# A change to a kernel

A Trainium2 kernel in Tile. Each change is traced through the code before it is run; then its result is given, and at the end why.

## The inputs

From the reference program:

~~~python
kernel_name = 'mk_macaron_d2_jaxref_r8_5292e3'
~~~

The reference program's inputs, by name, type and shape:

~~~text
L0_attn_x: float32 [2, 512, 512]
L0_attn_norm_w: float32 [512]
L0_attn_in_proj_w: float32 [18560, 512]
L0_attn_conv_w: float32 [10240, 4]
L0_attn_conv_b: float32 [10240]
L0_attn_dt_bias: float32 [128]
L0_attn_A_log: float32 [128]
L0_attn_Dp: float32 [128]
L0_attn_gnorm_w: float32 [8192]
L0_attn_out_proj_w: float32 [512, 8192]
L0_ffn_w1: int32 [5504, 64]
L0_ffn_s1: float32 [11008]
L0_ffn_w2: int32 [5504, 64]
L0_ffn_s2: float32 [11008]
L0_ffn_w3: int32 [5504, 64]
L0_ffn_s3: float32 [11008]
L1_attn_Wq: float32 [512, 512]
L1_attn_Wk: float32 [128, 512]
L1_attn_Wv: float32 [128, 512]
L1_attn_Wo: float32 [512, 512]
L1_ffn_Wq: float32 [64, 512]
L1_ffn_Wr: float32 [48, 64]
L1_ffn_aux_keys: float32 [128, 64]
L1_ffn_aux_values: float32 [128, 512]
L1_ffn_Wvd: float32 [32, 512]
L1_ffn_Wvu: float32 [512, 32]
L1_ffn_Wu1: float32 [128, 512]
L1_ffn_bu1: float32 [128]
L1_ffn_Wu2: float32 [1, 128]
L1_ffn_bu2: float32 [1]
L1_ffn_gate_w1: float32 []
L1_ffn_gate_bias: float32 []
L1_ffn_log_rel: float32 [128]
~~~

## The kernel

This version passes the check below. Parts that the changes do not touch are left out, as marked.

~~~python
from contextlib import ExitStack, contextmanager
import numpy as np
import concourse.bacc as bacc
import concourse.bass as bass
import concourse.tile as tile
from concourse import mybir
from concourse.bass_utils import run_bass_kernel_spmd as run_spmd
F32 = mybir.dt.float32
BF16 = mybir.dt.bfloat16
F32R = mybir.dt.float32r
I32 = mybir.dt.int32
AF = mybir.ActivationFunctionType
ALU = mybir.AluOpType
AX = mybir.AxisListType
P = 128
NB, S, D = 2, 512, 512
NT = NB * S // P
NC = S // P
KD = D // P
# ... lines 20 to 22 left out
def hidden_tiles():
    kinds = [list(range(i, HID // 32, 4)) for i in range(4)]
    tiles = [(k[4 * i : 4 * i + 4], [(n, 0, P)]) for n, k in enumerate(kinds) for i in range(2)]
    for n in range(3):
        rest = kinds[n][8:]
        if n < 2:
            tiles.append((rest + kinds[3][8 + n : 9 + n], [(n, 0, 96), (3, 96, P)]))
        else:
            tiles.append((rest + [HID // 32], [(n, 0, P)]))
    return tiles
HIDDEN = hidden_tiles()
NH, HP, NG = 128, 64, 8
PAIRS = NH // NG // 2
NPT = NH // 2
OT_HID, OT_B, OT_C, OT_DT = NPT, 2 * NPT, 2 * NPT + NG, 2 * NPT + 2 * NG
AH, AKV, HD = 32, 8, 16
BOT, RDIM, NSLOT, VB = 64, 48, 128, 32
BIG = 1e30
class Step:
    def __init__(self, g, b, q):
        self.g, self.b, self.q = g, b, q
        self.ct = g * PAIRS + q
        self.h0 = 2 * self.ct
        self.n = f"{self.ct}_{b}"
# ... lines 47 to 52 stand in the diff
        nc = self.nc
        self.const = ctx.enter_context(tc.tile_pool(name="const", bufs=1))
        self.xpool = ctx.enter_context(tc.tile_pool(name="xpool", bufs=1))
        self.dram = ctx.enter_context(
            tc.tile_pool(name="scratch", bufs=1, space=bass.MemoryType.DRAM)
        )
        masks = self.const.tile([P, 4, P], F32, name="masks")
        nc.sync.dma_start(out=masks, in_=a["masks"])
        self.ident = masks[:, 0, :]
        self.upper = masks[:, 1, :]
        self.below = masks[:, 2, :]
        self.ones = masks[:, 3, :]
        self.eps = self.const.tile([P, 2], F32, name="eps")
        nc.vector.memset(self.eps[:, 0:1], EPS)
        nc.vector.memset(self.eps[:, 1:2], 4.0 * EPS)
        self.npool = ctx.enter_context(tc.tile_pool(name="npool", bufs=1))
        self.x = [
            self.xpool.tile([P, D], F32, name=f"x{t}", tag=f"x{t}") for t in range(NT)
        ]
        self.normed = None
        self.load(0)
# ... lines 74 to 77 left out
    def ssm_const(self):
        with (
            self.tc.tile_pool(name="ssm_const", bufs=1) as pool,
            self.tc.tile_pool(name="early", bufs=1) as self.early,
        ):
            self.sc = pool
            self.small = pool.tile([P, 80 * 5 + 2 * NPT + KD], F32, name="small")
            self.later = pool.tile([P, S], F32, name="later")
            self.bias = pool.tile([P, 2, NH], F32, name="bias")
            yield
    @contextmanager
    def weights(self, name, w, w2):
        with (
            self.tc.tile_pool(name=f"w_{name}", bufs=w) as self.wpool,
            self.tc.tile_pool(name=f"w2_{name}", bufs=w2) as self.w2pool,
# ... lines 93 to 95 left out
    def banks(self, name, **tags):
        with ExitStack() as ctx:
            self.psum = {
                tag: ctx.enter_context(
                    self.tc.tile_pool(name=f"{name}_{tag}", bufs=n, space=bass.MemoryType.PSUM)
                )
                for tag, n in tags.items()
            }
            yield
    def ps(self, tag, shape, name):
        if tag not in self.psum:
            tag = "s"
        return self.psum[tag].tile(shape, F32, tag=tag, name=name)
    def w(self, src, name):
        t = self.wpool.tile([P, KD, P], F32, tag="w", name=name)
        self.nc.sync.dma_start(out=t, in_=src)
        return t
    def w2(self, src, name):
# ... lines 114 to 128 stand in the diff
            nc.vector.bn_aggr(out=mv[:, t, :], in_=st)
        def root(t, to):
            nc.scalar.activation(
                rstd[:, t:to], mv[:, t:to, 1], AF.Sqrt, bias=self.eps[:, 0:1]
            )
        def centre(t):
            r = rstd[:, t : t + 1]
            h = pool.tile([P, D], F32, tag="h", name=f"h_{tag}{t}", bufs=3)
            nc.vector.tensor_scalar(
                out=h, in0=self.x[t], scalar1=mv[:, t, 0:1], scalar2=r,
                op0=ALU.subtract, op1=ALU.mult,
            )
            done[t] = h if each is None else each(t, h)
        def start(t):
            stats(t)
            root(t, t + 1)
            r = rstd[:, t : t + 1]
            nc.vector.reciprocal(r, r)
            centre(t)
        def over(t, to):
            nc.vector.reciprocal(rstd[:, t:to], rstd[:, t:to])
        self.norm_steps = stats, root, over, centre
        def turn(t, bank="tr"):
            h = done.pop(t)
            pt = self.ps(bank, [P, KD, P], f"hps_{tag}{t}")
# ... lines 154 to 159 stand in the diff
            else:
                nc.vector.tensor_tensor(
                    out=dst, in0=pt, in1=gain.unsqueeze(2).to_broadcast([P, KD, P]), op=ALU.mult
                )
        return hT, start, turn
    def norm(self, tag, each=None, gain=None):
        hT, start, turn = self.norm_parts(tag, each, gain)
# ... lines 167 to 186 stand in the diff
            self.nc.vector.tensor_scalar(
                out=out,
                in0=in_,
                scalar1=28,
                scalar2=28,
                op0=ALU.logical_shift_left,
                op1=ALU.arith_shift_right,
            )
        else:
            self.nc.vector.tensor_scalar(
                out=out, in0=in_, scalar1=4, scalar2=None, op0=ALU.arith_shift_right
            )
    def unpack_in(self, pool, which, ht):
# ... lines 200 to 203 left out
        sc = pool.tile([P, KD, P], F32, tag="sc", name=f"sc{which}_{ht}", bufs=3)
        for half in range(2):
            rows = slice(half * 64, half * 64 + 64)
            nc.sync.dma_start(out=wi[rows], in_=q)
            nc.sync.dma_start(out=sc[rows], in_=s[half].partition_broadcast(64))
        wt = self.wpool.tile([P, KD, P], F32, tag="w", name=f"w{which}_{ht}")
        for half in range(2):
            rows = slice(half * 64, half * 64 + 64)
            self.nibble(wi[rows], wi[rows], half == 1)
        nc.vector.tensor_tensor(out=wt, in0=wi, in1=sc, op=ALU.mult)
        return wt
    def unpack_out(self, pool, ht):
        nc = self.nc
        wi = pool.tile([P, D], I32, tag="wi", name=f"wi2_{ht}", bufs=3)
        sc = pool.tile([P, D], F32, tag="sc", name=f"sc2_{ht}", bufs=3)
        nc.sync.dma_start(out=wi, in_=self.a["q2"][ht])
        for qd in range(4):
            rows = slice(qd * 32, qd * 32 + 32)
            nc.sync.dma_start(
                out=sc[rows], in_=self.a["s2"][ht, qd].partition_broadcast(32)
# ... lines 224 to 230 left out
        wt = self.w2pool.tile([P, D], F32, tag="w2", name=f"w2_{ht}")
        nc.vector.tensor_tensor(out=wt, in0=wi, in1=sc, op=ALU.mult)
        return wt
    def ffn_norm(self, n):
        hT, _, turn = self.norm_parts(f"f{n}")
        return hT, self.norm_steps, turn
    def ffn(self, n, then=None, during=None):
# ... lines 238 to 242 left out
        def weight(which, ht):
            if first:
                t = (
                    self.unpack_out(pool, ht)
                    if which == 2
                    else self.unpack_in(pool, which, ht)
                )
                keep = self.dram.tile(
                    list(t.shape), F32, name=f"keep{which}_{ht}", tag=f"k{which}_{ht}"
                )
                keeps.append((keep, t))
                self.kept[which, ht] = keep
                return t
            load = self.w2 if which == 2 else self.w
            return load(self.kept[which, ht], f"wk{which}_{ht}")
# ... lines 258 to 263 left out
        def product(dst, w, x, start=True, stop=True):
            for k in range(2):
                nc.tensor.matmul(
                    dst, lhsT=w[:, k, :], rhs=x[:, k, :],
                    start=start and k == 0, stop=stop and k == 1, skip_group_check=True,
                )
        def sums(ht):
# ... lines 271 to 284 left out
        def banks(b, *tags):
            return tuple(self.ps(tag, [P, S], f"f{i}{n}_{b}") for i, tag in enumerate(tags))
# ... lines 287 to 292 left out
        def gated(g, a):
            th = self.early.tile([P, S], F32, tag="th", name="th", bufs=2)
# ... lines 295 to 298 left out
        def begin(ht):
            w1, w3, s, u = ws[ht]
            g = act[ht]
            x, r2, r7 = st[ht] = tuple(
                self.ps(tag, [P, S], f"f{tag}{n}_{ht}") for tag in ("mm", "dd", "y")
# ... lines 304 to 310 left out
        def middle(ht):
            w1, w3, s, v = ws[ht]
            x, r2, r7 = st[ht]
# ... lines 314 to 332 left out
        with tc.tile_pool(name=f"ffn{n}", bufs=2) as pool, self.in_order():
# ... lines 334 to 345 left out
            hT, steps, turn = self.normed or self.ffn_norm(n)
            stats, root, over, centre = steps
# ... lines 348 to 410 left out
            parts = then() if then is not None else None
            if parts is not None:
                hT, start, turn = parts
            for t in range(NT):
                b, c = divmod(t, NC)
                po = self.ps("mm", [P, D], f"fo{n}_{t}")
                for ht in range(NHT):
                    nc.tensor.matmul(
                        po, lhsT=act[ht][:, b, c * P : (c + 1) * P], rhs=w2[ht],
# ... lines 420 to 432 left out
    def in_order(self):
        E = mybir.EngineType
        return self.tc.manual_schedule(engines={E.PE, E.DVE, E.Activation, E.Pool})
    def ssm(self, hT, start, turn):
        tc, nc = self.tc, self.nc
        self.hT, self.turn = hT, turn
# ... lines 439 to 448 left out
    def ssm_norm(self):
# ... lines 450 to 460 left out
        def each(t, h):
# ... lines 462 to 470 left out
    def dt_z(self, b):
        nc, (z, e, o) = self.nc, self.zeo
        bs = slice(b * NC, (b + 1) * NC)
        pz = self.ps("y", [P, NC, NH], f"pz{b}")
# ... lines 475 to 488 left out
    def dt_log(self, b):
        nc = self.nc
        bs = slice(b * NC, (b + 1) * NC)
# ... lines 492 to 497 left out
    def dt_rest(self, b):
        nc = self.nc
        bs = slice(b * NC, (b + 1) * NC)
# ... lines 501 to 511 left out
    def decay(self, b, name, tag):
        nc = self.nc
        bs = slice(b * NC, (b + 1) * NC)
# ... lines 515 to 521 left out
    def row(self, b, i, tag):
# ... lines 523 to 525 left out
        pt = self.ps(tag, [P, NC, P], f"rt{i}_{b}")
# ... lines 527 to 583 left out
    def first_tap(self, p, ct, name):
        w = self.convw[:, ct, :]
        acc = self.early.tile([P, S], F32, tag="acc", name=f"acc_{name}", bufs=2)
        self.nc.scalar.activation(acc, p, AF.Identity, bias=w[:, 4:5], scale=w[:, 3:4])
        return p, w, acc, name
    def conv_taps(self, p, w, acc, name):
# ... lines 590 to 594 left out
        th = self.early.tile([P, S], F32, tag="th", name=f"th_{name}", bufs=2)
# ... lines 596 to 613 left out
            sh["th" + name] = self.conv_taps(*c)
# ... lines 615 to 622 left out
    def group_bt(self, g, b):
        nc, sh = self.nc, self.sh[g, b]
        pt = self.ps("tr", [P, NC, P], f"bt{g}_{b}")
# ... lines 626 to 629 left out
    def group_cb(self, g, b):
        nc, sh = self.nc, self.sh[g, b]
        pc = self.ps("tr", [P, NC, P], f"cb{g}_{b}")
        for c in range(NC):
            cs = slice(c * P, (c + 1) * P)
# ... lines 635 to 669 left out
            self.po = [self.ps("po", [P, D], f"po{p2.n}_{c}") for c in range(NC)]
# ... lines 671 to 675 left out
    def period(self, n):
        nc, sp, a = self.nc, self.sp, self.a
        at = lambda i: self.steps[i] if 0 <= i < len(self.steps) else None
# ... lines 679 to 748 left out
        for one in late:
# ... lines 750 to 752 left out
        if p2 is not None:
            if n != len(self.steps):
                self.gather(p2)
            if p2.q == PAIRS - 1:
                pr = self.ps("tr", [P, NC], f"pr{p2.n}")
# ... lines 758 to 772 left out
        if cur is not None:
            if n > 0:
                nc.scalar.activation(cur.M[1], cur.M[1], AF.Exp)
            th = self.conv_taps(*conv)
# ... lines 777 to 789 left out
        elif p2 is not None and p2.q == PAIRS - 1:
            for half in range(2):
                add = self.early.tile([P, 2, D], F32, tag="ez"[half], name=f"add{p2.n}_{half}", bufs=1)
# ... lines 793 to 797 left out
        if p1 is not None:
            py = self.ps("y", [P, S], f"py{p1.n}")
            for c in range(NC):
                cs = slice(c * P, (c + 1) * P)
                for i in range(2):
                    ch = slice(i * HP, (i + 1) * HP)
                    nc.tensor.matmul(
                        py[ch, cs], lhsT=hc[:, c, ch],
# ... lines 806 to 808 left out
            for c in range(1, NC):
                cs = slice(c * P, (c + 1) * P)
                for i in range(2):
                    ch = slice(i * HP, (i + 1) * HP)
                    nc.tensor.matmul(
                        py[ch, cs], lhsT=st[:, c - 1, ch],
                        rhs=p1.Cs[:, i, cs.start - P : cs.stop - P],
# ... lines 816 to 818 left out
            nc.vector.scalar_tensor_tensor(
                out=p1.yg, in0=p1.hid, scalar=self.skip[:, p1.ct : p1.ct + 1], in1=py,
                op0=ALU.mult, op1=ALU.add,
# ... lines 822 to 826 left out
            else:
                sq = sp.tile([P, S], F32, tag="sq", name=f"sq{p1.n}", bufs=1)
                nc.scalar.activation(sq, p1.yg, AF.Square)
                nc.gpsimd.tensor_tensor(out=self.ssum, in0=self.ssum, in1=sq, op=ALU.add)
# ... lines 831 to 835 left out
        for one in late:
            one[2]()
        if n == len(self.steps):
            centre(2)
            turn(0)
            turn(1, "mm")
            centre(3)
        elif n == len(self.steps) + 1:
            self.normed[2](2, "dd")
            self.normed[2](3, "mm")
        elif n >= len(self.steps) - NC:
            if n == len(self.steps) - NC:
                self.normed = self.ffn_norm(1)
            self.normed[1][0](n - len(self.steps) + NC)
        self.setup_later(n)
        if cur is not None:
            if n:
                cur.pg = self.project(self.gw[cur.ct], b, f"pg{cur.n}")
            cur.pt = self.ps("tr", [P, NC, P], f"ht{cur.n}")
            for c in range(NC):
                nc.tensor.transpose(
# ... lines 857 to 862 stand in the diff
            ("m_wq", [P, KD, BOT]), ("m_wr", [BOT, RDIM]), ("m_keys", [BOT, NSLOT]),
# ... lines 864 to 870 stand in the diff
        sc = m["sc"] = pool.tile([P, 3], F32, name="m_sc")
        nc.sync.dma_start(out=sc, in_=a["m_sc"].partition_broadcast(P))
        nc.vector.tensor_scalar(out=sc, in0=sc, scalar1=0.5, scalar2=None, op0=ALU.mult)
        p = self.ps("tr", [P, S], "p_rk")
        nc.tensor.matmul(
            p[:RDIM, :NSLOT], lhsT=m["m_wr"], rhs=m["m_keys"], start=True, stop=True
        )
        m["rk"] = pool.tile([RDIM, NSLOT], F32, name="m_rk")
        nc.scalar.copy(m["rk"], p[:RDIM, :NSLOT])
        p = self.ps("tr", [P, S], "p_vd")
        for k in range(KD):
            nc.tensor.matmul(
# ... lines 883 to 889 stand in the diff
        m["slots"] = pool.tile([P, D], F32, name="m_slots")
        nc.scalar.copy(m["slots"], p)
    def memory(self, n, then=None):
        nc, m = self.nc, self.m
        with self.tc.tile_pool(name=f"mem{n}", bufs=1) as pool:
            mv2 = pool.tile([P, NT, 2], F32, name=f"mv2_{n}")
            def each(t, h):
                st = pool.tile([P, 6], F32, tag="bn2", name=f"bn2_{n}{t}", bufs=3)
                nc.vector.bn_stats(out=st, in_=h)
                nc.vector.bn_aggr(out=mv2[:, t, :], in_=st)
                nc.vector.scalar_tensor_tensor(
# ... lines 901 to 907 stand in the diff
            nc.vector.tensor_reduce(out=tot, in_=lv, axis=AX.X, op=ALU.add)
            pt = self.ps("tr", [P, 1], f"ptot{n}")
            nc.tensor.matmul(pt, lhsT=self.ones, rhs=tot, start=True, stop=True)
            nc.vector.tensor_scalar(
                out=tot, in0=pt, scalar1=1.0 / (NB * S), scalar2=1e-6, op0=ALU.mult, op1=ALU.add
            )
            nc.vector.reciprocal(tot, tot)
            u = pool.tile([P, NT], F32, name=f"u{n}")
            nc.vector.tensor_scalar(
                out=u, in0=lv, scalar1=tot, scalar2=0.5, op0=ALU.mult, op1=ALU.mult
            )
            sums = pool.tile([P, NT], F32, name=f"wsum{n}")
            learned = self.ps("y", [P, NT], f"learned{n}")
            wT = []
            for b in range(NB):
                pz = self.ps("mm", [P, S], f"pz{n}_{b}")
                for k in range(KD):
                    nc.tensor.matmul(
                        pz, lhsT=m["m_wu1"][:, k, :], rhs=hT[b][:, k, :],
# ... lines 927 to 929 left out
                nc.scalar.activation(z, pz, AF.Identity, bias=m["m_cols"][:, 0:1])
                th = pool.tile([P, S], F32, tag="zt", name=f"zt{n}_{b}", bufs=2)
                nc.vector.tensor_tensor(out=th, in0=z, in1=z, op=ALU.mult)
                nc.vector.tensor_scalar(
                    out=th, in0=th, scalar1=0.044715, scalar2=1.0, op0=ALU.mult, op1=ALU.add
                )
                nc.vector.tensor_tensor(out=th, in0=th, in1=z, op=ALU.mult)
                nc.scalar.activation(th, th, AF.Tanh, scale=float(np.sqrt(2.0 / np.pi)))
                nc.vector.scalar_tensor_tensor(
                    out=th, in0=th, scalar=1.0, in1=z, op0=ALU.add, op1=ALU.mult
                )
                for c in range(NC):
                    t = b * NC + c
                    nc.tensor.matmul(
                        learned[:, t : t + 1], lhsT=th[:, c * P : (c + 1) * P],
                        rhs=m["m_cols"][:, 1:2], start=True, stop=True,
                    )
                pq = self.ps("mm", [P, S], f"pq{n}_{b}")
                for k in range(KD):
                    nc.tensor.matmul(
                        pq[:BOT], lhsT=m["m_wq"][:, k, :], rhs=hT[b][:, k, :],
                        start=k == 0, stop=k == KD - 1,
                    )
                q = pool.tile([BOT, S], F32, tag="q", name=f"q{n}_{b}", bufs=2)
                nc.scalar.copy(q, pq[:BOT])
                pr = self.ps("mm", [P, S], f"prq{n}_{b}")
                nc.tensor.matmul(pr[:RDIM], lhsT=m["m_wr"], rhs=q, start=True, stop=True)
                rq = pool.tile([RDIM, S], F32, tag="rq", name=f"rq{n}_{b}", bufs=2)
                nc.scalar.copy(rq, pr[:RDIM])
                pw = self.ps("tr", [P, NC, P], f"pw{n}_{b}")
                for c in range(NC):
                    t = b * NC + c
                    cs = slice(c * P, (c + 1) * P)
                    ps = self.ps("dd", [P, 2, NSLOT], f"psc{n}_{t}")
                    nc.tensor.matmul(ps[:, 0, :], lhsT=rq[:, cs], rhs=m["rk"], start=True, stop=True)
# ... lines 965 to 967 left out
                    sc, at = (
# ... lines 969 to 976 left out
                    top = pool.tile([P, 8], F32, tag="top", name=f"top{n}_{t}", bufs=2)
                    rest = pool.tile([P, NSLOT], F32, tag="rest", name=f"rest{n}_{t}", bufs=2)
# ... lines 979 to 993 left out
                w = pool.tile([P, NC, P], F32, tag="wT", name=f"wT{n}_{b}", bufs=2)
# ... lines 995 to 997 left out
            nc.scalar.activation(g, learned, AF.Tanh, bias=m["sc"][:, 0:1], scale=0.25)
            nc.vector.tensor_scalar(
                out=g, in0=g, scalar1=1.0, scalar2=1.25, op0=ALU.add, op1=ALU.mult
            )
            nc.vector.tensor_tensor(out=g, in0=g, in1=u, op=ALU.add)
            for one, two, op0, op1 in (
                (0.0, 5.0, ALU.max, ALU.min),
                (0.5, 1.0 / 1.5, ALU.subtract, ALU.mult),
                (0.0, 1.0, ALU.max, ALU.min),
            ):
                nc.vector.tensor_scalar(
                    out=g, in0=g, scalar1=one, scalar2=two, op0=op0, op1=op1
                )
            nc.scalar.activation(
                g, g, AF.Tanh, bias=m["sc"][:, 2:3], scale=m["sc"][:, 1:2]
            )
            nc.vector.tensor_scalar(
                out=g, in0=g, scalar1=1.0, scalar2=0.5, op0=ALU.add, op1=ALU.mult
            )
            nc.vector.scalar_tensor_tensor(
                out=g, in0=g, scalar=0.05, in1=g, op0=ALU.is_ge, op1=ALU.mult
            )
            nc.vector.reciprocal(sums, sums)
            nc.vector.scalar_tensor_tensor(
                out=g, in0=g, scalar=0.5, in1=sums, op0=ALU.mult, op1=ALU.mult
            )
            with self.in_order():
                if then is not None:
                    hT, _, turn = then()
                    stats, root, over, centre = self.norm_steps
                for t in range(NT):
                    b, c = divmod(t, NC)
                    po = self.ps("mm", [P, D], f"pmo{n}_{t}")
                    nc.tensor.matmul(
                        po, lhsT=wT[b][:, c, :], rhs=m["slots"], start=True, stop=True
                    )
                    nc.vector.scalar_tensor_tensor(
                        out=self.x[t], in0=po, scalar=g[:, t : t + 1], in1=self.x[t],
                        op0=ALU.mult, op1=ALU.add,
                    )
                    if then is None:
                        continue
                    stats(t)
                    if t % NC == NC - 1:
                        root(t + 1 - NC, t + 1)
                    if t == NC:
                        over(0, NC)
                        for one in range(NC):
                            if one == NC - 1:
                                turn(0)
                            centre(one)
                        for one in range(1, NC):
                            turn(one)
                if then is not None:
                    over(NC, NT)
# ... lines 1053 to 1058 stand in the diff
        self.ws = {t: self.w(a["a_wqk"][t], f"a_wqk{t}") for t in (4, 0, 1, 2, 3)}
        self.rope = pool.tile([P, 4, S], F32, name="rope")
        nc.sync.dma_start(out=self.rope, in_=a["rope"])
        self.future = pool.tile([P, S], F32, name="future")
        nc.sync.dma_start(out=self.future, in_=a["a_future"])
        self.spread = pool.tile([P, 7, P], F32R, name="spread")
        self.pick = pool.tile([P, 8, P], F32R, name="pick")
        nc.gpsimd.dma_start(out=self.spread, in_=a["a_spread"])
        nc.gpsimd.dma_start(out=self.pick, in_=a["a_pick"])
        self.awo = [self.w2(a["a_wo"][k], f"a_wo{k}") for k in range(KD)]
        self.mask = pool.tile([P, 2, P], BF16, name="mask")
        nc.gpsimd.tensor_copy(self.mask[:, 0, :], self.ident)
        nc.gpsimd.tensor_scalar(
            out=self.mask[:, 1, :], in0=self.below, scalar1=-BIG, scalar2=None, op0=ALU.mult
        )
        self.V = [pool.tile([P, NC, AKV, 32], F32, name=f"V{b}") for b in range(NB)]
# ... lines 1075 to 1077 left out
        self.tops = [pool.tile([P, 4, 32], F32, name=f"top{i}") for i in range(NC)]
        for top in self.tops:
            nc.gpsimd.memset(top, 0.0)
    def attention(self, hT, *norm):
        self.hT = hT
        with self.tc.tile_pool(name="attn", bufs=1) as pool:
            self.ap = pool
            self.q2 = [pool.tile([P, NB, S], F32R, name=f"q2_{t}") for t in range(8)]
            self.k2 = [
                [pool.tile([P, NB, S], F32R, name=f"k2_{t}{i}") for i in range(2)]
                for t in range(2)
            ]
            self.mT, self.O = {}, {}
            with self.in_order():
                self.attend(*norm)
    def attend(self, turn, centre):
# ... lines 1094 to 1097 left out
        def measure(n=1):
            for one in ahead[:n]:
                self.maxima(0, 0, *one)
            del ahead[:n]
        for n in range(len(first) + 2):
            if n > 1:
                self.rotated(*first[n - 2])
            p = self.ps("pq", [P, 2, S], f"pqk_{n}") if n <= len(first) else None
            for half in range(2):
                if n < len(first):
                    self.qk(*first[n], half, p[:, 0, :])
                if n > 3:
                    measure()
                if n < NC and not half:
                    turn(NC + n, "mx")
            if n == 0:
                centre(NT - 1)
# ... lines 1115 to 1118 left out
            if n > 1:
                b, u = first[n - 2]
                tags = ("mx", "mx", "av", "s") if u == 4 else ("av", "s")
                for i, tag in enumerate(tags):
                    self.spread_out(b, u, i, tag)
        measure(len(ahead))
        self.turn_maxima(0, 0)
        jobs = {}
        def job(n, j, f, *args):
            jobs.setdefault((n, j), []).append((f, args))
        for t, u in ((0, 4), (2, 0), (4, 1), (6, 2), (8, 3)):
            job(t, 1, self.qk, 1, u, 0)
            job(t, 2, self.qk, 1, u, 1)
            job(t, 3, self.rotate, 1, u)
            job(t + 1, 0, self.rotated, 1, u)
            for i in range(4 if u == 4 else 2):
# ... lines 1135 to 1143 stand in the diff
        tiles = [(b, t) for b in range(NB) for t in range(8)]
        steps = [(b, t, j) for b, t in tiles for j in range(NC)]
        order = {
            0: (units[0], "weigh", "weights", "normalise", units[1]),
            1: ("weights", units[2], "weigh", units[3]),
            2: ("weights", units[4], "weigh", units[5]),
            3: ("weights", "weigh"),
        }
        for n, (b, t, j) in enumerate(steps):
            to = tiles[n // NC + 1] if n // NC + 1 < len(tiles) else None
            for one in order[j]:
                if one == "weights":
                    self.weights_of(b, t, j)
                elif one == "weigh":
                    if n:
                        self.weigh(*steps[n - 1])
                elif one == "normalise":
                    if n:
                        self.normalise(*tiles[n // NC - 1])
                elif to:
                    self.maxima(*to, *one)
            for f, args in jobs.get((n // NC, j), ()):
                f(*args)
            if j == NC - 1 and to:
                self.turn_maxima(*to)
        self.weigh(*steps[-1])
        self.normalise(*tiles[-1])
        k = KD - 1
        pt = self.ps("s", [P, NC, P], "pot_last")
        oT = self.ap.tile([P, NC, P], F32, tag="oT", name="oT_last", bufs=3)
        for c in range(NC):
            o = self.O[1][:, c].rearrange("p t d -> p (t d)")
            self.nc.tensor.transpose(pt[:, c, :], o[:, k * P :], self.ident)
        self.nc.scalar.copy(oT, pt)
        for c in range(NC):
            self.out_product(1, c, k, KD, "mx", {k: oT[:, c, :]})
    def parts(self, hi, lo, x):
        self.nc.scalar.copy(hi, x)
        self.nc.vector.tensor_tensor(out=lo, in0=x, in1=hi, op=ALU.subtract)
    def qk(self, b, u, half, p=None):
        nc, pool = self.nc, self.ap
        if half == 0:
            self.st[b, u] = {"p": self.ps("s", [P, S], f"pqk{u}_{b}") if p is None else p}
        st = self.st[b, u]
        ks = range(2 * half, 2 * half + 2)
        for k in ks:
            nc.tensor.matmul(
                st["p"], lhsT=self.ws[u][:, k, :], rhs=self.hT[b][:, k, :],
                start=k == 0, stop=k == KD - 1,
            )
        if half == 0:
# ... lines 1195 to 1200 left out
        r = pool.tile([P, 2, S], F32, tag="r2", name=f"r{u}_{b}", bufs=2)
# ... lines 1202 to 1226 left out
    def spread_out(self, b, u, n, tag):
        nc = self.nc
        parts = self.st[b, u]["rparts"]
# ... lines 1230 to 1237 left out
        half, i = divmod(n, 2)
# ... lines 1239 to 1250 left out
    def maxima(self, b, t, first, *tiles):
        nc = self.nc
        ps = [self.ps("mx", [P, S], f"s{b}_{t}_{tiles[0]}_{first + y}") for y in range(2)]
        at, o = {}, 0
# ... lines 1255 to 1265 left out
        for y in range(2):
            s = first + y
            for i in tiles:
                nk = (i + 1) * P
                junk = self.ap.tile([P, S], F32, tag="junk", name=f"j{b}_{t}_{i}_{s}", bufs=2)
                nc.vector.tensor_tensor_reduce(
                    out=junk[:, :nk], in0=ps[y][:, at[i]], in1=self.future[:, S - nk :],
                    scale=1.0, scalar=-3e38, op0=ALU.add, op1=ALU.max,
                    accum_out=self.tops[i][:, s, t : t + 1],
                )
    def turn_maxima(self, b, t):
        nc = self.nc
        pt = self.ps("s", [P, NC, P], f"pm{b}_{t}")
        for i, top in enumerate(self.tops):
# ... lines 1280 to 1288 left out
        ps = [self.ps("pq", [P, 2, S], f"w{b}_{t}_{j}_{x}") for x in range(2)]
# ... lines 1290 to 1310 left out
    def weigh(self, b, t, j):
        nc = self.nc
        if j == 0:
            self.av = self.ps("av", [P, S], f"av{b}_{t}")
# ... lines 1315 to 1322 left out
        if j == NC - 1:
            self.oraw = self.ap.tile([P, S], F32, tag="oraw", name=f"oraw{b}_{t}", bufs=2)
            nc.scalar.copy(self.oraw, self.av)
    def normalise(self, b, t):
        nc = self.nc
        pt = self.ps("s", [P, NC, 4, 32], f"po{b}_{t}")
        for c in range(NC):
            nc.tensor.transpose(
                pt[:, c, :, :].rearrange("p s d -> p (s d)"), self.oraw[:, c * P : (c + 1) * P],
                self.ident,
            )
        if b not in self.O:
            self.O[b] = self.xpool.tile([P, NC, 8, 4 * HD], F32, tag=f"hT{b}", name=f"O{b}")
        r = self.ap.tile([P, NC, 4], F32, tag="r", name=f"r{b}_{t}", bufs=2)
        nc.vector.reciprocal(r, pt[:, :, :, HD])
        nc.vector.tensor_tensor(
            out=self.O[b][:, :, t, :].rearrange("p c (s d) -> p c s d", d=HD),
            in0=pt[:, :, :, :HD],
            in1=r.unsqueeze(3).to_broadcast([P, NC, 4, HD]), op=ALU.mult,
        )
    def out_turn(self, b, c, k0, k1):
        nc = self.nc
        o = self.O[b][:, c].rearrange("p t d -> p (t d)")
        pt = self.ps("s", [P, KD, P], f"pot{b}_{c}_{k0}")
        for k in range(k0, k1):
            nc.tensor.transpose(pt[:, k, :], o[:, k * P : (k + 1) * P], self.ident)
# ... lines 1349 to 1351 left out
        nc.scalar.copy(oT[:, k0:k1, :], pt[:, k0:k1, :])
    def out_product(self, b, c, k0, k1, tag, oT=None):
        nc = self.nc
        oT = oT or {k: self.oT[b, c][:, k, :] for k in range(k0, k1)}
        po = self.ps(tag, [P, D], f"pao{b}_{c}_{k0}")
        for k in range(k0, k1):
            nc.tensor.matmul(po, lhsT=oT[k], rhs=self.awo[k], start=k == k0, stop=k == k1 - 1)
        xt = self.x[b * NC + c]
        nc.vector.tensor_tensor(out=xt, in0=po, in1=xt, op=ALU.add)
    def store(self):
        for t in range(NT):
            self.nc.sync.dma_start(out=self.out[t * P : (t + 1) * P, :], in_=self.x[t])
def body(tc, a, out):
    with ExitStack() as ctx:
        k = Kernel(tc, ctx, a, out)
        four = {"tr": 2, "mm": 2, "dd": 2, "y": 2}
        with k.ssm_const(), k.weights("a", 20, 12):
            with k.banks("psum_a", **four):
                parts = k.ffn(0, k.ssm_norm, k.ssm_setup)
            k.ssm(*parts)
            with k.banks("psum_d", **four):
                k.ffn(1)
        with k.banks("psum_e", dd=2, y=2, tr=2, mm=2):
            k.memory_setup(ctx.enter_context(tc.tile_pool(name="memory", bufs=1)))
# ... lines 1376 to 1385 stand in the diff
    m = np.zeros((P, 4, P), np.float32)
    m[:, 0] = i[:, None] == i[None]
    m[:, 1] = i[:, None] <= i[None]
    m[:, 2] = i[:, None] > i[None]
    m[:, 3] = 1
    return m
def spreads():
    m = np.zeros((P, 7, P), np.float32)
    for s in range(0, P, HD):
        for d in range(HD // 2):
            m[s + d + HD // 2, 0, s + d] = -1
            m[s + d, 0, s + d + HD // 2] = 1
    for half in range(2):
        for s in range(4):
            for d in range(HD):
                i, o = 64 * half + HD * s + d, 32 * s + d
                m[i, 1 + 2 * half, o] = m[i, 2 + 2 * half, o + HD] = 1
                m[i, 5 + half, o] = m[i, 5 + half, o + HD] = 1
    return m
def picks():
    m = np.zeros((4, 32, 8, P), np.float32)
# ... lines 1407 to 1409 left out
def rope():
    freq = np.float32(1.0) / np.float32(10000.0) ** (
        np.arange(0, HD, 2, dtype=np.float32) / np.float32(HD)
    )
    ang = np.outer(freq, np.arange(S, dtype=np.float32))
    head = np.stack([np.tile(f(ang), (2, 1)) for f in (np.cos, np.sin)], axis=1)
    head = np.concatenate([head * np.float32(0.25), head], axis=1)
    return np.tile(head, (P // HD, 1, 1)).astype(np.float32)
def w_tiles(w):
    o, i = w.shape
    return w.reshape(o // P, P, i // P, P).transpose(0, 3, 2, 1)
def by_hidden(v, block=1):
    n = 32 // block
    v = np.pad(v, [(0, n)] + [(0, 0)] * (v.ndim - 1))
    blocks = np.concatenate([t[0] for t in HIDDEN])
    return v.reshape(-1, n, *v.shape[1:])[blocks].reshape(-1, *v.shape[1:])
def layout(v):
    a = {"x": v["L0_attn_x"].reshape(NB * S, D), "masks": masks()}
    later = np.arange(P)[:, None] < np.arange(P)[None]
    a["later"] = np.tile(later, (1, NC)).astype(np.float32)
# ... lines 1430 to 1435 left out
    w = by_hidden(np.concatenate([w, w], axis=1).reshape(D, HID).T)
    a["q2"] = w.reshape(NHT, P, D)
    s = np.repeat(v["L0_ffn_s2"], 2).reshape(D, HID // 32).T
    s = by_hidden(s, 32)
    a["s2"] = s.reshape(NHT, 4, D)
# ... lines 1441 to 1443 left out
    a["ssm_small"] = np.concatenate(
# ... lines 1445 to 1450 left out
        axis=1,
# ... lines 1452 to 1493 left out
~~~

## The check

Each version is built for the chip and then run in the instruction-level simulator with its race detector on. The run must end, and the outputs must be finite and agree with the reference within bounds. A version can fail by a data race, a semaphore race, a deadlock, NaN or inf, wrong values, a read of memory that it has not written, or a refusal by the build. The simulator fills memory that was never written with NaN and refuses most reads of bytes that still belong to an earlier tile. Tile gives a tile its slot at its first write; tiles of one tag take their slots in the order in which the code first writes them, while other ready work may be reordered; a deadlock over slots is found when the kernel is built. The race detector takes semaphore waits and drains, with what follows from them, as order. Queue order serves between TensorE's matmuls and transposes, except in the row-tile case below; on another engine it does not order a compute instruction's write after an earlier compute instruction's read, whatever the distance. It also counts as data races, when nothing orders them, two engines on one PSUM bank and 32-partition quadrant, reads included; two matmuls from different row tiles of one tiling mode into one bank and quadrant; and two Pool instructions in which different Q7 cores both read or both write the same 16 partitions, the cores being counted from each operand's start partition. A wait on an engine's compute instruction covers its earlier compute instructions. Most reads of SBUF or PSUM bytes last written under another tensor's name are refused, padding included.

## Change 1, to the kernel above

~~~diff
--- before.py
+++ after.py
@@ -47,6 +47,163 @@
     def after(self):
         g, b = divmod(NB * self.g + self.b + 1, NB)
         return (g, b) if g < NG else None
+class Memory:
+    def __init__(self, k, n, pool, work):
+        self.k, self.nc, self.n, self.pool, self.work = k, k.nc, n, pool, work
+        self.hT, self.start, self.turn = k.norm_parts(f"m{n}", self.half, lazy=True)
+        self.steps = k.norm_steps
+        self.mv, self.rstd = k.norm_values
+        self.sums = pool.tile([P, NT], F32, name=f"wsum{n}")
+        self.u = pool.tile([P, NT], F32, name=f"u{n}")
+        self.g = pool.tile([P, NT], F32, name=f"gate{n}")
+        self.th, self.q, self.rq, self.at, self.wT = {}, {}, {}, {}, {}
+    @property
+    def m(self):
+        return self.k.m
+    def half(self, t, h):
+        x = self.k.x[t]
+        self.nc.vector.scalar_tensor_tensor(
+            out=x, in0=h, scalar=0.5, in1=x, op0=ALU.mult, op1=ALU.add
+        )
+        return h
+    def spread(self):
+        nc, n, lv = self.nc, self.n, self.u
+        nc.vector.tensor_tensor(out=lv, in0=self.mv[:, :, 1], in1=self.rstd, op=ALU.mult)
+        nc.vector.tensor_tensor(out=lv, in0=lv, in1=self.rstd, op=ALU.mult)
+        nc.scalar.activation(lv, lv, AF.Ln, bias=self.k.ones[:, 0:1])
+        tot = self.pool.tile([P, 1], F32, name=f"tot{n}")
+        nc.vector.tensor_reduce(out=tot, in_=lv, axis=AX.X, op=ALU.add)
+        pt = self.k.ps("y", [P, 1], f"ptot{n}")
+        nc.tensor.matmul(pt, lhsT=self.k.ones, rhs=tot, start=True, stop=True)
+        nc.vector.tensor_scalar(
+            out=tot, in0=pt, scalar1=1.0 / (NB * S), scalar2=1e-6, op0=ALU.mult, op1=ALU.add
+        )
+        nc.vector.reciprocal(tot, tot)
+        nc.vector.tensor_scalar(
+            out=lv, in0=lv, scalar1=tot, scalar2=0.5, op0=ALU.mult, op1=ALU.mult
+        )
+    def learn(self, b):
+        nc, n, m = self.nc, self.n, self.m
+        pz = self.k.ps("dd", [P, S], f"pmz{n}_{b}")
+        for k in range(KD):
+            nc.tensor.matmul(
+                pz, lhsT=m["m_wu1"][:, k, :], rhs=self.hT[b][:, k, :],
+                start=k == 0, stop=k == KD - 1,
+            )
+        z, th = self.work("acc", f"mz{n}_{b}"), self.work("th", f"mt{n}_{b}")
+        nc.scalar.activation(z, pz, AF.Identity, bias=m["m_cols"][:, 0:1])
+        self.th[b] = z, th
+    def gelu(self, b):
+        nc, (z, th) = self.nc, self.th[b]
+        nc.vector.tensor_tensor(out=th, in0=z, in1=z, op=ALU.mult)
+        nc.vector.tensor_scalar(
+            out=th, in0=th, scalar1=0.044715, scalar2=1.0, op0=ALU.mult, op1=ALU.add
+        )
+        nc.vector.tensor_tensor(out=th, in0=th, in1=z, op=ALU.mult)
+        nc.scalar.activation(th, th, AF.Tanh, scale=float(np.sqrt(2.0 / np.pi)))
+    def learned(self, b):
+        nc, n, m = self.nc, self.n, self.m
+        z, th = self.th.pop(b)
+        nc.vector.scalar_tensor_tensor(
+            out=th, in0=th, scalar=1.0, in1=z, op0=ALU.add, op1=ALU.mult
+        )
+        pl = self.k.ps("y", [P, NC], f"pl{n}_{b}")
+        for c in range(NC):
+            nc.tensor.matmul(
+                pl[:, c : c + 1], lhsT=th[:, c * P : (c + 1) * P], rhs=m["m_cols"][:, 1:2],
+                start=True, stop=True,
+            )
+        g = self.g[:, b * NC : (b + 1) * NC]
+        nc.scalar.activation(g, pl, AF.Tanh, bias=m["sc"][:, 0:1], scale=0.25)
+    def query(self, b):
+        nc, n, m = self.nc, self.n, self.m
+        pq = self.k.ps("dd", [P, S], f"pmq{n}_{b}")
+        for k in range(KD):
+            nc.tensor.matmul(
+                pq[:BOT], lhsT=m["m_wq"][:, k, :], rhs=self.hT[b][:, k, :],
+                start=k == 0, stop=k == KD - 1,
+            )
+        q = self.q[b] = self.work("q", f"mq{n}_{b}")[:BOT]
+        nc.scalar.copy(q, pq[:BOT])
+    def route(self, b):
+        nc, n, m, q = self.nc, self.n, self.m, self.q[b]
+        pr = self.k.ps("dd", [P, S], f"pmr{n}_{b}")
+        nc.tensor.matmul(pr[:RDIM], lhsT=m["m_wr"], rhs=q, start=True, stop=True)
+        rq = self.rq[b] = self.work("rq", f"mrq{n}_{b}")[:RDIM]
+        nc.scalar.copy(rq, pr[:RDIM])
+    def score(self, b, c):
+        nc, n, m = self.nc, self.n, self.m
+        t = b * NC + c
+        cs = slice(c * P, (c + 1) * P)
+        ps = self.k.ps("y", [P, 2, NSLOT], f"psc{n}_{t}")
+        nc.tensor.matmul(ps[:, 0, :], lhsT=self.rq[b][:, cs], rhs=m["rk"], start=True, stop=True)
+        nc.tensor.matmul(ps[:, 1, :], lhsT=self.q[b][:, cs], rhs=m["m_keys"], start=True, stop=True)
+        sc, at, rest = (
+            self.pool.tile([P, NSLOT], F32, tag=x, name=f"{x}{n}_{t}", bufs=1 + (x == "at"))
+            for x in ("sc", "at", "rest")
+        )
+        for i, (dst, size) in enumerate(((sc, RDIM), (at, BOT))):
+            nc.vector.scalar_tensor_tensor(
+                out=dst, in0=ps[:, i, :], scalar=1.0 / float(np.sqrt(size)), in1=m["rel"],
+                op0=ALU.mult, op1=ALU.add,
+            )
+        top = self.pool.tile([P, 8], F32, tag="top", name=f"top{n}_{t}", bufs=2)
+        nc.vector.max(out=top, in_=sc)
+        nc.vector.match_replace(out=rest, in_to_replace=top, in_values=sc, imm_value=-3e38)
+        nc.vector.tensor_tensor(out=rest, in0=rest, in1=sc, op=ALU.is_equal)
+        nc.vector.scalar_tensor_tensor(
+            out=at, in0=rest, scalar=-BIG, in1=at, op0=ALU.mult, op1=ALU.add
+        )
+        nc.vector.tensor_reduce(out=top[:, 0:1], in_=at, axis=AX.X, op=ALU.max, negate=True)
+        nc.scalar.activation(
+            at, at, AF.Exp, bias=top[:, 0:1], accum_out=self.sums[:, t : t + 1]
+        )
+        self.at[t] = at
+    def weight(self, b, c):
+        nc, n = self.nc, self.n
+        if c == 0:
+            self.pw = self.k.ps("dd", [P, NC, P], f"pmw{n}_{b}")
+        nc.tensor.transpose(self.pw[:, c, :], self.at.pop(b * NC + c), self.k.ident)
+        if c == NC - 1:
+            w = self.wT[b] = self.work("wT", f"mw{n}_{b}")
+            nc.scalar.copy(w, self.pw.rearrange("p c t -> p (c t)"))
+    def gate(self, b):
+        nc, m = self.nc, self.m
+        bs = slice(b * NC, (b + 1) * NC)
+        g, sums = self.g[:, bs], self.sums[:, bs]
+        nc.vector.tensor_scalar(
+            out=g, in0=g, scalar1=1.0, scalar2=1.25, op0=ALU.add, op1=ALU.mult
+        )
+        nc.vector.tensor_tensor(out=g, in0=g, in1=self.u[:, bs], op=ALU.add)
+        for one, two, op0, op1 in (
+            (0.0, 5.0, ALU.max, ALU.min),
+            (0.5, 1.0 / 1.5, ALU.subtract, ALU.mult),
+            (0.0, 1.0, ALU.max, ALU.min),
+        ):
+            nc.vector.tensor_scalar(out=g, in0=g, scalar1=one, scalar2=two, op0=op0, op1=op1)
+        nc.scalar.activation(g, g, AF.Tanh, bias=m["sc"][:, 2:3], scale=m["sc"][:, 1:2])
+        nc.vector.reciprocal(sums, sums)
+        nc.vector.tensor_scalar(
+            out=g, in0=g, scalar1=1.0, scalar2=0.5, op0=ALU.add, op1=ALU.mult
+        )
+        nc.vector.scalar_tensor_tensor(
+            out=g, in0=g, scalar=0.05, in1=g, op0=ALU.is_ge, op1=ALU.mult
+        )
+        nc.vector.scalar_tensor_tensor(
+            out=g, in0=g, scalar=0.5, in1=sums, op0=ALU.mult, op1=ALU.mult
+        )
+    def add(self, t):
+        nc = self.nc
+        b, c = divmod(t, NC)
+        po = self.k.ps("mm", [P, D], f"pmo{self.n}_{t}")
+        nc.tensor.matmul(
+            po, lhsT=self.wT[b][:, c * P : (c + 1) * P], rhs=self.m["slots"],
+            start=True, stop=True,
+        )
+        x = self.k.x[t]
+        nc.vector.scalar_tensor_tensor(
+            out=x, in0=po, scalar=self.g[:, t : t + 1], in1=x, op0=ALU.mult, op1=ALU.add
+        )
 class Kernel:
     def __init__(self, tc, ctx, a, out):
         self.tc, self.nc, self.a, self.out = tc, tc.nc, a, out
@@ -114,15 +271,14 @@
         t = self.w2pool.tile([P, D], F32, tag="w2", name=name)
         self.nc.sync.dma_start(out=t, in_=src)
         return t
-    def norm_parts(self, tag, each=None, gain=None):
+    def norm_parts(self, tag, each=None, gain=None, lazy=False):
         nc, pool = self.nc, self.npool
         mv = pool.tile([P, NT, 2], F32, tag="mv", name=f"mv_{tag}", bufs=2)
         rstd = pool.tile([P, NT], F32, tag="rstd", name=f"rstd_{tag}", bufs=2)
-        hT = [
-            self.xpool.tile([P, KD, S], F32, tag=f"hT{b}", name=f"hT{b}_{tag}")
-            for b in range(NB)
-        ]
+        new = lambda b: self.xpool.tile([P, KD, S], F32, tag=f"hT{b}", name=f"hT{b}_{tag}")
+        hT = [None if lazy else new(b) for b in range(NB)]
         done = {}
+        self.norm_values = mv, rstd
         def stats(t):
             st = pool.tile([P, 6], F32, tag="bnst", name=f"bnst_{tag}{t}", bufs=3)
             nc.vector.bn_stats(out=st, in_=self.x[t])
@@ -154,6 +310,8 @@
             for k in range(KD):
                 nc.tensor.transpose(pt[:, k, :], h[:, k * P : (k + 1) * P], self.ident)
             c = t % NC
+            if hT[t // NC] is None:
+                hT[t // NC] = new(t // NC)
             dst = hT[t // NC][:, :, c * P : (c + 1) * P]
             if gain is None:
                 nc.scalar.copy(dst, pt)
@@ -167,20 +325,6 @@
         for t in range(NT):
             start(t)
             turn(t)
-        return hT
-    def norm_in_order(self, tag, each):
-        with self.in_order():
-            hT, _, turn = self.norm_parts(tag, each)
-            stats, root, over, centre = self.norm_steps
-            for b in range(NB):
-                for t in range(b * NC, (b + 1) * NC):
-                    stats(t)
-                root(b * NC, (b + 1) * NC)
-            for b in range(NB):
-                over(b * NC, (b + 1) * NC)
-                for t in range(b * NC, (b + 1) * NC):
-                    centre(t)
-                    turn(t)
         return hT
     def nibble(self, out, in_, low):
         if low:
@@ -857,6 +1001,9 @@
                     cur.pt[:, c, :], cur.hid[:, c * P : (c + 1) * P], self.ident
                 )
     def memory_setup(self, pool):
+        with self.tc.tile_pool(name="mem_made", bufs=1) as made:
+            self.memory_constants(pool, made)
+    def memory_constants(self, pool, made):
         nc, a = self.nc, self.a
         m = self.m = {}
         for name, shape in (
@@ -864,7 +1011,8 @@
             ("m_vals", [P, KD, NSLOT]), ("m_wvd", [P, KD, VB]), ("m_wvu", [VB, D]),
             ("m_wu1", [P, KD, P]), ("m_cols", [P, 2]),
         ):
-            m[name] = pool.tile(shape, F32, name=name)
+            at = made if name in ("m_vals", "m_wvd", "m_wvu") else pool
+            m[name] = at.tile(shape, F32, name=name)
             nc.sync.dma_start(out=m[name], in_=a[name])
         m["rel"] = pool.tile([P, NSLOT], F32, name="m_rel")
         nc.sync.dma_start(out=m["rel"], in_=a["m_rel"].partition_broadcast(P))
@@ -883,7 +1031,7 @@
                 p[:VB, :NSLOT], lhsT=m["m_wvd"][:, k, :], rhs=m["m_vals"][:, k, :],
                 start=k == 0, stop=k == KD - 1,
             )
-        vd = pool.tile([VB, NSLOT], F32, name="m_vd")
+        vd = made.tile([VB, NSLOT], F32, name="m_vd")
         nc.scalar.copy(vd, p[:VB, :NSLOT])
         p = self.ps("tr", [P, D], "p_vu")
         nc.tensor.matmul(p, lhsT=vd, rhs=m["m_wvu"], start=True, stop=True)
@@ -901,7 +1049,7 @@
                     out=self.x[t], in0=h, scalar=0.5, in1=self.x[t], op0=ALU.mult, op1=ALU.add
                 )
                 return h
-            hT = (self.norm_in_order if n else self.norm)(f"m{n}", each)
+            hT = self.norm(f"m{n}", each)
             lv = pool.tile([P, NT], F32, name=f"lv{n}")
             nc.scalar.activation(lv, mv2[:, :, 1], AF.Ln, bias=self.ones[:, 0:1])
             tot = pool.tile([P, 1], F32, name=f"tot{n}")
@@ -1053,6 +1201,45 @@
                     for t in range(NC, NT - 1):
                         centre(t)
                     return hT, turn, centre
+    def begin_last(self, pool):
+        pairs = {}
+        def work(tag, name):
+            if tag == "wT":
+                return pool.tile([P, S], F32, name=name)
+            if self.tail is not None:
+                return self.tail.tile([P, S], F32, name=name)
+            if tag in ("acc", "q"):
+                pair = self.ap.tile([P, 2, S], F32, tag="r2", name=name, bufs=2)
+                pairs["th" if tag == "acc" else "rq"] = pair[:, 1, :]
+                return pair[:, 0, :]
+            return pairs.pop(tag)
+        self.last, self.tail = Memory(self, 1, pool, work), None
+    def end_last(self):
+        m = self.last
+        stats, root, over, centre = m.steps
+        with self.in_order():
+            for t in range(NC, NT):
+                stats(t)
+            root(NC, NT)
+            over(NC, NT)
+            for t in range(NC, NT):
+                centre(t)
+                m.turn(t)
+        m.spread()
+        m.learn(1)
+        m.gelu(1)
+        m.query(1)
+        m.route(1)
+        m.learned(1)
+        m.gate(0)
+        for c in range(NC):
+            m.score(1, c)
+            m.weight(1, c)
+        for t in range(NC):
+            m.add(t)
+        m.gate(1)
+        for t in range(NC, NT):
+            m.add(t)
     def attention_setup(self, pool):
         nc, a = self.nc, self.a
         self.wv = self.w(a["a_wv"], "a_wv")
@@ -1135,9 +1322,23 @@
                 n, j = divmod(4 * t + 5 + i, 4)
                 job(n, j, self.spread_out, 1, u, i, "s")
         job(3, 3, self.project_values, 1)
+        m = self.last
+        stats, root, over, centre = m.steps
+        def at(n, f, *args):
+            job(*divmod(n, NC), f, *args)
         for c in range(NC):
-            job(9 + c, 1, self.out_turn, 0, c, 0, KD)
-            job(9 + c, 2, self.out_product, 0, c, 0, KD, "s")
+            at(37 + 2 * c, self.out_turn, 0, c, 0, KD)
+            at(38 + 2 * c, self.out_product, 0, c, 0, KD, "s")
+            at(38 + 2 * c, stats, c)
+            at(46 + c, centre, c)
+            at(47 + c, m.turn, c)
+            at(56 + 2 * c - (c == 3), m.score, 0, c)
+            at(57 + 2 * c - (c == 3), m.weight, 0, c)
+        at(45, root, 0, NC)
+        jobs[divmod(46, NC)].insert(0, (over, (0, NC)))
+        for n, f in ((51, m.learn), (52, m.query), (53, m.gelu), (54, m.route), (55, m.learned)):
+            at(n, f, 0)
+        for c in range(NC):
             for j, f, *tag in ((1, self.out_turn), (2, self.out_product, "mx")):
                 n, j = divmod(4 * 14 + j + c, 4)
                 job(n, j, f, 1, c, 0, KD - 1, *tag)
@@ -1376,10 +1577,12 @@
             ctx.enter_context(k.weights("b", 6, 4))
             k.attention_setup(ctx.enter_context(tc.tile_pool(name="attn_const", bufs=1)))
             parts = k.memory(0, lambda: k.norm_parts("a"))
-        with k.banks("psum_b", pq=2, mx=2, av=1, s=1):
-            k.attention(*parts)
-        with k.banks("psum_c", **four):
-            k.memory(1)
+        with tc.tile_pool(name="mem1", bufs=1) as pool:
+            k.begin_last(pool)
+            with k.banks("psum_b", pq=2, mx=2, av=1, s=1):
+                k.attention(*parts)
+            with k.banks("psum_c", **four), tc.tile_pool(name="mem2", bufs=1) as k.tail:
+                k.end_last()
         k.store()
 def masks():
     i = np.arange(P)
~~~

### Trace

1. The diff in order.
- New class `Memory`: splits the last memory block into `spread`, `learn`, `gelu`, `learned`, `query`, `route`, `score`, `weight`, `gate` and `add`. PSUM comes from `ps` tags `dd`, `y`, `mm`; SBUF from `pool` tags `sc`, `at`, `rest`, `top` and from `work`.
- `norm_parts`: gains `lazy`, exposes `norm_values`, and makes hT at first `turn`. `norm_in_order` is removed.
- `memory_setup`: `m_vals`, `m_wvd`, `m_wvu`, `vd` move to a short-lived pool `mem_made`.
- `memory`: always uses `norm`.
- `begin_last`/`end_last`: `work` lends halves of the `r2` pairs during attention; the second batch runs afterwards.
- `attend`: batch 0's out products move to steps 37 to 44, and the memory steps for batch 0 are scheduled at steps 38 to 62.
- `body`: pool `mem1` is open around attention; `psum_b` stays `pq=2, mx=2, av=1, s=1`; `mem2` is open for the tail.

2. `Memory.half` and `spread`. The old code took statistics of the normalised h; the new one computes `mv[:, :, 1] * rstd * rstd`, which is the variance of h by scaling. `Ln` with bias `ones` is kept. All eight columns of `mv` and `rstd` are filled before `m.spread()`: batch 0 in steps 38 to 46, batch 1 at the top of `end_last`. Values agree.

3. Does `over` on rows 0 to 3 run between `root` and `centre`? `at(45, root, 0, NC)`; key (11, 2) exists because `at(46, centre, 0)` made it, and `insert(0, (over, (0, NC)))` puts the reciprocal first. Order is right.

4. Lazy hT. O[0] sits under tag `hT0` with one slot, 4*8*64 = 2048 floats. Its last read is `out_turn(0, 3)` at step 37+6 = 43. `hT0_m1` is first written by `m.turn(0)` at step 47. O[0] is complete at step 32, when `normalise(*tiles[7])` runs, before the first `out_turn` at 37. No stale bytes there. For batch 1, `hT1_m1` is first written in `end_last`, after the last O[1] transpose in `attend`.

5. `stats(c)` at 38+2c: appended after `out_product(0, c)` in the same step, so x[c] is final. `centre(c)` at 46+c and `turn(c)` at 47+c leave at most two h tiles alive, against `bufs=3`. That fits.

6. `work` in attention: `acc` takes an `r2` tile and stores its second half under `th`; `q` does the same for `rq`. `learn` (51) asks for both halves of one pair and `query` (52) takes a second pair, `route` (54) pops its half. Two pairs fit `bufs=2`, provided the rotate users of `r2` for batch 1 are done; the rotate jobs stop at n = 8, step 35. Batch 0's reads of `q` and `rq` last until step 61, and no printed `r2` tile is requested after them in attention. Closed.

7. PSUM tags in attention. `ps` says `if tag not in self.psum: tag = "s"`. Under `psum_b` the keys are pq, mx, av, s, so `dd`, `y`, `mm` and `tr` all become `s`, a pool with one buffer. Every new memory step for batch 0 therefore draws on one slot. Is any of those tiles kept across another request for it?

8. Short tiles first. `learn`: `pmz` is written by four matmuls and read by the Identity activation in the same call. `query` (`pmq`), `route` (`pmr`), `learned` (`pl`) and `score` (`psc`) each finish reading in their own call. The moved `out_product(0, c, ..., "s")` also finishes in its call, and so does `turn`. These only wait for the previous holder.

9. `weight` is different: `if c == 0: self.pw = self.k.ps("dd", [P, NC, P], ...)`, then one transpose per call, and only `if c == NC - 1` does `nc.scalar.copy(w, ...)` read it. Step numbers from `at(56 + 2 * c - (c == 3), m.score, 0, c)` and `at(57 + 2 * c - (c == 3), m.weight, 0, c)`: score at 56, 58, 60, 61; weight at 57, 59, 61, 62. So `pmw1_0` is first written at 57 and its last accessor is the copy at 62.

10. Requests for `s` between 57 and 62: `score(0, 1)` at 58 through tag `y`; `turn_maxima` at step 59 (j = 3, `to` = tiles[15]); `normalise(*tiles[14])` at 60; `score(0, 2)` at 60; `score(0, 3)` at 61; and the batch-1 `out_turn` jobs at 57 to 60, each with `self.ps("s", ...)`. All of these need a slot that `pmw1_0` still holds.

11. Can the wait end? The first matmul of `psc1_1` at step 58 needs the release of `pmw1_0`. That release depends on all its accessors, including the transpose of `at[1]` at 59. `at[1]` is produced by `score(0, 1)` from `psc1_1`. So the data dependence alone forms a cycle: score 1 waits for the slot, the slot waits for weight 1, weight 1 waits for score 1. `in_order` also holds PE to code order, so no reordering could open it. Could another bank serve? `s=1` is the only count printed for the tag, and the fallback is fixed. The cycle stands.

12. The original `memory` allocated `pw` under `tr` and the score tiles under `dd`, separate two-buffer pools; in `end_last` under `psum_c` `dd` and `y` exist again, so the second batch is sound there.

13. Remaining places. `mem_made` closes after `p_vu` has been read into `m_slots`; `m_vals`, `m_wvd` and `m_wvu` are not read later in `Memory`. Space: `mem1` adds two `wT` of 2 KiB, four 512-byte tiles and small columns, about 6.3 KiB, against about 5 KiB freed from `memory`; growth is small and the total cannot be formed from the printed lines. `rq` slices `[:RDIM]` and `q` slices `[:BOT]` start at partition 0, and the matmul operands match in row count. No Pool instruction is added.

14. Weighing: the numeric rewrite, hT slots and `r2` loans hold. The `s` slot held by `pmw1_0` from step 57 to 62, with `psc1_1` needed in between, is certain on every schedule. It is expected to surface as a slot deadlock when the kernel is built, before any simulated value or race.

Verdict before the run: it deadlocks (chance of passing: 3 in 100).

### Result

The version deadlocked.

~~~text
DeadlockException: Deadlock detected!
Tile pot1_0_0_18024 (needed by I-18025, InstMatmult from kernel.py::1549) is waiting for a slot of tag 's' of pool 'psum_b_s' (bufs=1); all of that tag's slots are held by pmw1_0_18022.
If the tiles on a line above must be live at the same time, raise bufs= for their tag or give some of them another tag.
  line 1693, in kernel: with tile.TileContext(nc) as tc:
~~~

## Trying a fix

Steps 9 to 11 found it: `pmw1_0` is the message's holder of tag 's', pool `psum_b_s`, bufs=1; the waiter `pot1_0_0` is step 10's batch-1 `out_turn` at 57, earlier than `psc1_1`. The repair must evacuate each transpose within its own `weight` call.

~~~diff
--- before.py
+++ after.py
@@ -163,9 +163,8 @@
         nc, n = self.nc, self.n
         if c == 0:
-            self.pw = self.k.ps("dd", [P, NC, P], f"pmw{n}_{b}")
-        nc.tensor.transpose(self.pw[:, c, :], self.at.pop(b * NC + c), self.k.ident)
-        if c == NC - 1:
-            w = self.wT[b] = self.work("wT", f"mw{n}_{b}")
-            nc.scalar.copy(w, self.pw.rearrange("p c t -> p (c t)"))
+            self.wT[b] = self.work("wT", f"mw{n}_{b}")
+        pw = self.k.ps("dd", [P, P], f"pmw{n}_{b}_{c}")
+        nc.tensor.transpose(pw, self.at.pop(b * NC + c), self.k.ident)
+        nc.scalar.copy(self.wT[b][:, c * P : (c + 1) * P], pw)
     def gate(self, b):
         nc, m = self.nc, self.m
~~~

Each `pmw` tile is now written and read in one call, so `s` is free before the next request, and columns of `wT` keep the layout that `add` reads. No PSUM buffer or SBUF byte is added; three more copies per batch appear. A second fault hidden by the deadlock remains possible: another `s` tile in a left-out line. The other printed memory tiles finish in their calls, so passing is likely. Chance of passing: 83 in 100.

The patched version passed the check.

The run confirms that no slot deadlock remains and that the outputs agree with the reference in the check; the patched version was not run on a chip. The patch cures the fault: the last read of each `pmw` tile stands before the next request for the slot. It gives up the single copy of four transposes per batch and keeps the moved memory steps. The "must" before the patch is too strict: given space for four `at` buffers in place of two, the four transposes and one copy could also stand together in one call after the last score. The printed code shows no other place to mend.

## Why change 1 failed

The rule rests on the code's fallback and on the message: with one slot, no use that a tile still needs may stand behind the first write of the next tile on the same engine where `in_order` fixes that engine's order, or depend on that write. Here `in_order` keeps the remaining transposes into `pmw1_0` behind the waiting matmul on PE. Before the change, `memory(1)` ran after attention under `psum_c`, with `pw` under `tr` and the scores under `dd`, each with two buffers.

On a chip. The build stops while the instructions are being ordered, so no program exists and nothing reaches a chip.

The trace in hindsight. Steps 9 to 11 decided it, and they hold. Step 11 argued from the score tile at step 58, while the build stopped one step earlier, at an `out_turn` request that step 10 had listed; both waits stand behind the same holder. Step 7 says too much in "Every new memory step": `stats`, `root`, `over`, `centre` and `gelu` ask for no PSUM tile. The patched version's pass settles, for the check, the questions of the `hT0` slot (step 4), the `r2` loans (step 6) and the space total (step 13), none of which the repair touches. Step 6 rested partly on left-out rotate lines, and step 13 formed no total.

To carry over. When work is moved onto a pool with few slots, here one reached by a fallback, check each tile against every other tile first written under that tag between its first write and its last use. If the slots are all held and each holder still has a use that stands behind the waiting instruction on an engine whose order `in_order` fixes, or that needs its result, the cycle closes.
